# A change to a kernel

A Trainium2 kernel in raw Bass. Each change is traced through the code before it is run; then its result is given, and at the end why.

## The inputs

The reference program's inputs, by name, type and shape:

~~~text
x: float32 [2, 1024, 256]
ctx_1024: float32 [2, 77, 256]
L0_attn_g1: float32 [256]
L0_attn_Wq: float32 [1024, 256]
L0_attn_Wkv: float32 [128, 256]
L0_attn_Wout: float32 [256, 1024]
L0_attn_g2: float32 [256]
L0_xattn_W_q: float32 [256, 256]
L0_xattn_b_q: float32 [256]
L0_xattn_W_k: float32 [256, 256]
L0_xattn_b_k: float32 [256]
L0_xattn_W_v: float32 [256, 256]
L0_xattn_b_v: float32 [256]
L0_xattn_W_out: float32 [256, 256]
L0_xattn_b_out: float32 [256]
L0_ffn_w_router: float32 [256, 4]
L0_ffn_w_v: float32 [4, 256, 2048]
L0_ffn_w_proj: float32 [4, 1024, 256]
~~~

## The kernel

This version passes the check below. Parts that the changes do not touch are left out, as marked.

~~~python
from contextlib import ExitStack
import concourse.bass as bass
from concourse import mybir
F32 = mybir.dt.float32
F32R = mybir.dt.float32r
I32 = mybir.dt.int32
ACT = mybir.ActivationFunctionType
ALU = mybir.AluOpType
AX = mybir.AxisListType
P = 128
BATCH, SEQ, DIM = 2, 1024, 256
TOKENS = BATCH * SEQ
TILES = TOKENS // P
TPB = SEQ // P
CH = DIM // P
HEADS, DH = 16, 64
GROUPS = 4
HPG = HEADS // GROUPS
QKV = HEADS * DH + 2 * DH
NQ = 3
QB = QKV // NQ
HPB = QB // DH
CTX, CPAD = 77, 80
XH, XD = 16, 16
HK = XH * CPAD
HKC = HK // P
SB = 4 * CPAD
EXP, HID = 4, 1024
SORTED = TOKENS // P + EXP - 1
ROW = DIM + 1
EPS = 1e-5
SIM_SCALE = 16.0
NEG = -1e30
RING = 4
KV = TPB + 2
XS = 4
WB = 3
STAGES = [
# ... lines 39 to 41 left out
    ("xattn_out", 0, -3, 0.18), ("norm_x", 0, 2, 0.22), ("heads_out", 0, 0, 0.26),
    ("out_proj", 0, -1, 0.28), ("z_turn", 0, 2, 0.34),
# ... lines 44 to 47 left out
    ("qkv", 1, 2, 0.62), ("probs_sum", 0, -2, 0.65), ("qkv", 2, 2, 0.66), ("z2_norm", 0, -1, 0.68),
    ("qkv_squares", 0, 2, 0.72), ("heads_out", 2, 0, 0.76), ("qkv_sums", 0, 2, 0.78),
    ("probs_norm", 0, -2, 0.70),
]
READER = {
# ... lines 53 to 58 stand in the diff
LATER = {"pe": 0, "dve": 2, "act": 3, "pool": 3}
AT_THE_END = {"xattn_out": 0.50, "x2_logits": 0.64}
UNITS = 2 * EXP * CH
EARLY = [("weights_high", 0, TILES, 6), ("weights_high", 1, TILES, 6), ("weights_low", 0, TILES, 7),
# ... lines 63 to 66 left out
IDLE_POSITIONS = 8
MIN_POSITIONS = 8
FIRST_SLOT, LAST_SLOT = -2, TILES - 1 + 3
def plan_steps():
    steps, start = [], []
    for t in range(TILES):
        for g in range(GROUPS):
            start.append(len(steps))
            steps += [(t, g, j) for j in range(t % TPB + 1)]
    start.append(len(steps))
    return steps, start
# ... lines 78 to 83 stand in the diff
            ks = []
            most = len(own) - AHEAD
            for n, k in enumerate(own[:most]):
                ks += [k] + [None] * (max(most, MIN_POSITIONS - AHEAD) * (n + 1) // most - len(ks) - 1)
            ks += own[most:]
        else:
            ks = [None] * IDLE_POSITIONS
        here = [[] for _ in ks]
        placed = []
        for name, part, shift, at in STAGES:
            n = int(at * len(ks))
            if name == "heads_out" and shift == 0 and 0 <= slot < TILES:
                n = max(n, ks.index(start[GROUPS * slot + part + 1] - 1) + 1)
            if slot > TILES and name in AT_THE_END:
                at = AT_THE_END[name]
                n = int(at * len(ks))
            placed.append((n, at, name, part, slot + shift))
# ... lines 101 to 132 stand in the diff
    N_SIDE = len(freed)
    x_rows = x.rearrange("(t p) d -> p t d", p=P)
    with ExitStack() as keep:
        def sem(name):
            return keep.enter_context(nc.semaphore(name))
        def sb(ctx, name, shape, dt=F32):
            return ctx.enter_context(nc.sbuf_tensor(name, shape, dt))
# ... lines 140 to 146 left out
        xall = sb(keep, "xall", [P, TILES, ROW])
        ident = sb(keep, "ident", [P, P])
        half = sb(keep, "half", [P, HEADS + 2])
        logits = sb(keep, "logits", [P, TILES, EXP])
        pos_i = sb(keep, "pos_i", [P, TILES], I32)
        expert_i = sb(keep, "expert_i", [P, SORTED + 1], I32)
        tri = sb(keep, "tri", [P, P])
        ones = sb(keep, "ones", [P, P])
# ... lines 155 to 160 stand in the diff
        wq2 = sb(temp, "wq2", [P, CH, DIM])
        wo2 = sb(temp, "wo2", [P, CH, DIM])
        ctxs = sb(temp, "ctxs", [P, CH, BATCH * CTX])
        bcol = sb(temp, "bcol", [P, 3, CH])
        bqb = sb(temp, "bqb", [P, CH, P])
        kvT = sb(temp, "kvT", [P, 4, BATCH, CPAD])
        own = sb(temp, "own", [P, 8, CPAD])
        kbd = sb(temp, "kbd", [P, CH, 8, CPAD])
        vbd = sb(temp, "vbd", [P, CH, 8, CPAD])
        braw = sb(temp, "braw", [P, HK])
        bhi = sb(temp, "bhi", [P, HK], F32R)
# ... lines 172 to 209 stand in the diff
        onT = sb(early, "onT", [P, HEADS * DH // P, P])
        st2 = sb(early, "st2", [P, 6])
        mv2 = sb(early, "mv2", [P, LN, 2])
        ri2 = sb(early, "ri2", [P, LN, 1])
# ... lines 214 to 219 left out
        sc = sb(early, "sc", [P, XH, CPAD])
        sm = sb(early, "sm", [P, XH])
        rsm = sb(early, "rsm", [P, XH])
        pT = sb(early, "pT", [P, HKC, P])
# ... lines 224 to 257 left out
        W = [keep.enter_context(nc.psum_tensor(f"W{n}", [P, 512], F32)) for n in range(WB)]
        HT = [W[2], S[2]]
        sorted_rows = nc.dram_tensor("sorted_rows", [SORTED * P, ROW], F32, kind="Internal").ap()
        x_in = [sem(f"x_in{b}") for b in range(BATCH)]
        w_in = sem("w_in")
        wk_in = sem("wk_in")
        wo_in = sem("wo_in")
        rows_in = sem("rows_in")
        consts = sem("consts")
        spread = sem("spread")
        dconst = sem("dconst")
        wq_scaled = sem("wq_scaled")
        side_ready = sem("side_ready")
        act_freed = sem("act_freed")
        dve_freed = sem("dve_freed")
        own_ok = sem("own_ok")
        bd_ready = sem("bd_ready")
# ... lines 275 to 280 stand in the diff
        z_ready = sem("z_ready")
        sq_ready = sem("sq_ready")
        ss_ready = sem("ss_ready")
        ssc_ready = sem("ssc_ready")
# ... lines 285 to 345 left out
        def freed_wait(eng, job):
            if job >= WB:
                who, n = freed[job - WB]
                eng.wait_ge(act_freed if who == "act" else dve_freed, n)
# ... lines 350 to 354 left out
        def program(engine):
            for n in range(len(positions) + LATER[engine]):
                k = positions[n] if n < len(positions) else None
                m = n - LATER[engine]
                yield k, side[m] if m >= 0 else []
        def freed_count(name, part, t):
            return freed[job_of[name, part, t]][1]
        def job_count(name, part, t):
# ... lines 363 to 377 stand in the diff
                sp.dma_start(sorted_rows[n * P:(n + 1) * P, :], pad_row[:]).then_inc(pad_out, 16)
            sp.wait_ge(pv_done, N_STEPS)
            sp.wait_ge(v_ready, 2 * TILES)
            for n in range(UNITS):
                e, c, a = n // (2 * CH), n // 2 % CH, n % 2
                if n >= RAW:
                    sp.wait_ge(wlo_ready, n - RAW + 1)
                sp.dma_start(raw[:, n % RAW, :], w_v[e, c * P:(c + 1) * P, a * HID:(a + 1) * HID])\
                    .then_inc(raw_in[n % RAW], 16)
                if RAW <= n + 1 < RAW + EXP:
                    e = n + 1 - RAW
                    sp.dma_start(wps[:, e], w_proj[e].rearrange("(c p) n -> p c n", p=P)).then_inc(ffn_w, 16)
            sp.wait_ge(scattered, 16 * TILES)
            for n in range(SORTED):
                if n >= XS:
                    sp.wait_ge(stored[(n - XS) % 2], 16 * ((n - XS) // 2 + 1))
                sp.dma_start(xs[:, n % XS, :], sorted_rows[n * P:(n + 1) * P, :]).then_inc(xs_in[n % XS], 16)
        @block.gpsimd
        def _(pool):
# ... lines 397 to 403 left out
            nc.gpsimd.memset(g2b[0:1, 0:1], 0.0).then_inc(consts, 1)
            pool.wait_ge(consts, 8)
            nc.gpsimd.affine_select(out=ident[:], in_=ident[:], compare_op=ALU.not_equal, fill=1.0, base=0,
                                    pattern=[[-1, P]], channel_multiplier=1).then_inc(consts, 1)
            nc.gpsimd.affine_select(out=tri[:], in_=tri[:], compare_op=ALU.is_gt, fill=0.0, base=0,
                                    pattern=[[1, P]], channel_multiplier=-1).then_inc(consts, 1)
            nc.gpsimd.affine_select(out=own[:], in_=own[:], compare_op=ALU.is_ge, fill=0.0, base=0,
                                    pattern=[[-XD, 8], [0, CPAD]], channel_multiplier=1).then_inc(own_ok, 1)
            for n in range(2):
                nc.gpsimd.affine_select(out=rowm[:, n:n + 1], in_=rowm[:, n:n + 1], compare_op=ALU.not_equal,
                                        fill=1.0, base=-n, pattern=[[0, 1]], channel_multiplier=1).then_inc(consts, 1)
            pool.wait_ge(own_ok, 1)
            nc.gpsimd.affine_select(out=own[:], in_=own[:], compare_op=ALU.is_ge, fill=0.0, base=XD - 1,
                                    pattern=[[XD, 8], [0, CPAD]], channel_multiplier=-1).then_inc(own_ok, 1)
            nc.gpsimd.iota(xall[:, :, DIM:ROW].bitcast(I32), pattern=[[P, TILES], [0, 1]], base=0,
                           channel_multiplier=1).then_inc(consts, 1)
            nc.gpsimd.iota(pad_row[:, DIM:ROW].bitcast(I32), pattern=[[0, 1]], base=TOKENS,
                           channel_multiplier=0).then_inc(consts, 1)
            pool.dma_start(g2b[0:1, :], g2.rearrange("(a n) -> a n", a=1)).then_inc(rows_in, 16)
# ... lines 423 to 435 stand in the diff
                n_root += 1
                pool.wait_ge(ln_step, n_root)
                if n_root > LN:
                    pool.wait_ge(ln_step, n_root)
                nc.gpsimd.tensor_tensor(rs2[:, n_root % LN, :], ri2[:, n_root % LN, :], half[:, 0:1], ALU.pow).then_inc(ln_root, 1)
            for k, stages in program("pool"):
                if k is not None and steps[k][2] == steps[k][0] % TPB:
                    pool.wait_ge(p_ready, k + 1)
                    blk = pr[:, k % RING, :].rearrange("p (h q) -> p h q", h=HPG)
                    nc.gpsimd.affine_select(out=blk, in_=blk, compare_op=ALU.is_ge, fill=0.0, base=0,
                                            pattern=[[0, HPG], [1, P]], channel_multiplier=-1).then_inc(masked, 1)
                for name, part, t, job in stages:
                    if name == "qkv_sums":
# ... lines 449 to 451 left out
                        nc.gpsimd.tensor_tensor(rn[:, 0:HEADS + 1], ssc[:, 0:HEADS + 1], half[:, 0:HEADS + 1],
                                                ALU.pow).then_inc(rn_ready, 1)
# ... lines 454 to 486 left out
            for t in range(TILES):
                pool.indirect_dma_start(out=sorted_rows, out_offset=bass.IndirectOffsetOnAxis(ap=pos_i[:, t:t + 1], axis=0),
                                        in_=xall[:, t, :], in_offset=None).then_inc(scattered, 16)
            for n in range(SORTED):
                pool.wait_ge(f_step, n + 1)
                nc.gpsimd.tensor_tensor(frs[:], fri[:], half[:, 0:1], ALU.pow).then_inc(f_root, 1)
# ... lines 493 to 499 left out
        def _(act):
            def carry_off(G_):
                act.wait_ge(pv_done, group_start[G_ + 1])
                if G_ >= 2:
                    act.wait_ge(rl_ready, G_ - 1)
                nc.scalar.copy(oT[0:DH + 1, G_ % 2, :], O[G_ % 2][0:DH + 1, :]).then_inc(ot_ready, 1)
            def weights_high(n):
                act.wait_ge(raw_in[n % RAW], 16 * (n // RAW + 1))
# ... lines 508 to 532 stand in the diff
                        .then_inc(p_ready, 1)
                if 0 <= n - AHEAD < len(positions) and positions[n - AHEAD] in group_end:
                    carry_off(group_end[positions[n - AHEAD]])
                for name, part, t, job in stages:
                    if name == "z_turn":
                        act.wait_ge(side_ready, job + 1)
                        if t >= 1:
                            act.wait_ge(side_ready, job_count("qkv", 2, t - 1))
                        nc.scalar.copy(zT[:].rearrange("p c n -> p (c n)"), W[job % WB][:, 0:DIM]).then_inc(act_freed, 1)
                    elif name == "qkv":
                        act.wait_ge(side_ready, job + 1)
# ... lines 544 to 546 left out
                        nc.scalar.copy(qraw[:, part * QB:(part + 1) * QB], W[job % WB][:, 0:QB]).then_inc(act_freed, 1)
                    elif name == "qkv_squares":
                        act.wait_ge(act_freed, freed_count("qkv", 2, t))
# ... lines 550 to 559 left out
                    elif name == "q_turn" and part in (0, 2):
# ... lines 561 to 563 left out
                        nc.scalar.copy(qT[t % 2][:, 4 * part:4 * part + 4, :].rearrange("p h q -> p (h q)"),
                                       W[job % WB][:]).then_inc(act_freed, 1)
                    elif name == "q_turn" and part == 4:
                        act.wait_ge(side_ready, job + 1)
                        if t >= KV:
                            act.wait_ge(s_ready, group_start[GROUPS * TPB * ((t - KV) // TPB + 1)])
                        nc.scalar.copy(kT[:, t % KV].rearrange("p a k -> p (a k)"), W[job % WB][:, 0:2 * P])\
                            .then_inc(act_freed, 1)
                    elif name == "out_turn":
                        act.wait_ge(side_ready, job + 1)
                        if t >= 1 and part == 0:
                            act.wait_ge(side_ready, job_count("out_proj", 0, t - 1))
                        nc.scalar.copy(onT[:, 4 * part:4 * part + 4, :].rearrange("p c q -> p (c q)"), W[job % WB][:])\
                            .then_inc(act_freed, 1)
                    elif name == "z2_turn":
                        act.wait_ge(side_ready, job + 1)
                        if t >= 1:
                            act.wait_ge(side_ready, job_count("scores", 3, t - 1))
                        nc.scalar.copy(z2T[:].rearrange("p c n -> p (c n)"), W[job % WB][:, 0:DIM]).then_inc(act_freed, 1)
# ... lines 583 to 588 stand in the diff
                        act.wait_ge(side_ready, job + 1)
                        if t >= 1 and part == 0:
                            act.wait_ge(side_ready, job_count("xattn_out", 0, t - 1))
                        c = min(4, HKC - 4 * part)
                        nc.scalar.copy(pT[:, 4 * part:4 * part + c, :].rearrange("p c q -> p (c q)"),
                                       W[job % WB][:, 0:c * P]).then_inc(act_freed, 1)
            act.wait_ge(act_freed, max(n for e, n in freed if e == "act"))
# ... lines 596 to 600 left out
            nc.scalar.activation(warm[:], half[:, 0:1], ACT.Silu)
# ... lines 602 to 627 left out
        def _(dve):
# ... lines 629 to 636 left out
            def root_of(src):
# ... lines 638 to 640 left out
                own_step(nc.vector.bn_stats(st2[:], src))
# ... lines 642 to 644 left out
                nc.vector.tensor_scalar(ri2[:, n, :], mv2[:, n, 1:2], EPS, None, ALU.add).then_inc(ln_step, 1)
            def normed(out_, src):
# ... lines 647 to 649 left out
                return nc.vector.tensor_scalar(out_, src, mv2[:, n_used % LN, 0:1], rs2[:, n_used % LN, :],
                                               ALU.subtract, ALU.mult)
            def weights_low(n):
                dve.wait_ge(whi_ready, n + 1)
                nc.vector.tensor_tensor(whl[:, n, 1, :], raw[:, n % RAW, :], whl[:, n, 0, :].bitcast(F32),
                                        ALU.subtract).then_inc(wlo_ready, 1)
            nc.vector.memset(floor[:, 0:HEADS], 3.90625e-27).then_inc(dconst, 1)
            nc.vector.memset(floor[:, HEADS:HEADS + 2], 1e-24).then_inc(dconst, 1)
            nc.vector.memset(rn[:], 1.0).then_inc(dconst, 1)
# ... lines 659 to 664 stand in the diff
            for t in range(TILES):
                dve.wait_ge(stats_ok, t + 1)
                nc.vector.bn_aggr(mv[:, t, :], stat[:, t, :]).then_inc(stats_ok, 1)
            dve.wait_ge(stats_ok, 2 * TILES)
            nc.vector.tensor_scalar(rin[:], mv[:, :, 1], 1.0 + EPS, EPS * EPS, ALU.mult, ALU.add).then_inc(stats_in, 1)
# ... lines 670 to 712 stand in the diff
                    t, _, j = steps[k]
                    if j == t % TPB:
                        diag += 1
                        dve.wait_ge(masked, diag)
                    else:
                        dve.wait_ge(p_ready, k + 1)
                    if k >= RING:
                        dve.wait_ge(pv_done, k - RING + 1)
                    nc.vector.tensor_copy(ph[:, k % RING, :], pr[:, k % RING, :]).then_inc(ph_ready, 1)
                    dve.wait_ge(ph_ready, k + 1)
# ... lines 723 to 729 stand in the diff
                                                ALU.subtract, ALU.mult).then_inc(z_ready, 1)
                    elif name == "qkv_sums":
                        dve.wait_ge(sq_ready, t + 1)
                        if t >= 1:
                            dve.wait_ge(ssc_ready, t)
                        nc.vector.tensor_reduce(ss[:], sq[:].rearrange("p (h d) -> p h d", d=DH), AX.X, ALU.add)\
# ... lines 736 to 739 left out
                        nc.vector.tensor_tensor(ssc[:], ss[:], floor[:], ALU.max).then_inc(ssc_ready, 1)
                    elif name == "q_norm":
# ... lines 742 to 745 left out
                        nc.vector.tensor_tensor(qn[:], qraw[:].rearrange("p (h d) -> p h d", d=DH),
                                                rn[:].unsqueeze(2).broadcast_to([P, HEADS + 2, DH]), ALU.mult)\
# ... lines 748 to 765 left out
                    elif name == "heads_out":
                        dve.wait_ge(side_ready, job + 1)
                        src = W[job % WB][:, 0:HPG * (DH + 1)].rearrange("p (h d) -> p h d", d=DH + 1)
# ... lines 769 to 796 left out
                    elif name == "scores":
# ... lines 798 to 800 left out
                        src = W[job % WB][:, 0:SB].rearrange("p (h k) -> p h k", k=CPAD)
# ... lines 802 to 856 left out
            while d < TILES:
                src, dst = sums
                if 2 * d == TILES:
                    dst = base[:, 1:TILES + 1, :]
# ... lines 861 to 892 left out
            def norm_rows(n):
                src = xs[:, n % XS, 0:DIM]
# ... lines 895 to 907 left out
            def add_rows(n):
# ... lines 909 to 911 left out
                nc.vector.tensor_tensor(res[:, n % 2, :], xs[:, n % XS, 0:DIM], W[1][:, 0:DIM], ALU.add)\
# ... lines 913 to 915 left out
            for n in range(SORTED):
                if n + 1 < SORTED:
                    norm_rows(n + 1)
                for c in range(2):
                    dve.wait_ge(gate_ready, 2 * n + c + 1)
                    dve.wait_ge(up_ready, 2 * n + 2)
                    nc.vector.tensor_tensor(gate[:, n % 2, c * 512:(c + 1) * 512], gate[:, n % 2, c * 512:(c + 1) * 512],
                                            O[c][:], ALU.mult).then_inc(h_ready, 1)
                if n + 1 < SORTED:
                    rows_low(n + 1)
                if n >= 1:
                    add_rows(n - 1)
            add_rows(SORTED - 1)
        @block.tensor
# ... lines 930 to 965 stand in the diff
                    pe.wait_ge(p_ready, k - AHEAD + 1)
                if g == 0 and j == 0:
                    pe.wait_ge(act_freed, freed_count("q_turn", 4, t))
                    pe.wait_ge(dve_freed, freed_count("q_turn", 3, t))
                ks = (t - t % TPB + j) % KV
                q = qT[t % 2][:, HPG * g:HPG * (g + 1), :].rearrange("p h q -> p (h q)")
                nc.tensor.matmul(S[k % AHEAD][:], kT[:, ks, 0, :], q, start=True, stop=False)
                nc.tensor.matmul(S[k % AHEAD][:], kT[:, ks, 1, :], q, start=False, stop=True).then_inc(s_ready, 1)
            def values_of(k):
                t, g, j = steps[k]
                G_ = GROUPS * t + g
                o = O[G_ % 2][0:DH + 1, :]
                if j == 0:
# ... lines 979 to 984 stand in the diff
                pe.wait_ge(ph_ready, k + 1)
                nc.tensor.matmul(o, vhi[:, vs, 0:DH + 1], ph[:, k % RING, :], start=j == 0, stop=False)
                nc.tensor.matmul(o, vlo[:, vs, 0:DH + 1], ph[:, k % RING, :], start=False, stop=False)
                pe.wait_ge(pl_ready, k + 1)
                nc.tensor.matmul(o, vhi[:, vs, 0:DH + 1], pl[:, k % RING, :], start=False, stop=last).then_inc(pv_done, 1)
            for k, stages in program("pe"):
                if k == 0:
                    for n in range(AHEAD):
                        scores_of(n)
                if k is not None:
                    values_of(k)
                    if k + AHEAD < N_STEPS:
# ... lines 997 to 1009 stand in the diff
                            mm = nc.tensor.matmul(W[job % WB][:, 0:QB], zT[:, c, :], wqkv[:, c, part * QB:(part + 1) * QB],
                                                  start=c == 0, stop=c == CH - 1)
                        mm.then_inc(side_ready, 1)
                    elif name == "q_turn":
                        pe.wait_ge(qlo_ready, t + 1)
                        pe.wait_ge(kdup_ready, 2 * (t + 1))
                        freed_wait(pe, job)
                        for h in range(4 if part < 4 else 2):
                            src = qhl[:, 4 * part + h].bitcast(F32) if part < 4 else kdup[:, h]
                            mm = nc.tensor.transpose(W[job % WB][:, h * P:(h + 1) * P], src.rearrange("p a d -> p (a d)"),
                                                     ident[:])
                        mm.then_inc(side_ready, 1)
                    elif name == "heads_out":
                        pe.wait_ge(ot_ready, GROUPS * t + part + 1)
                        freed_wait(pe, job)
                        for h in range(HPG):
                            mm = nc.tensor.transpose(W[job % WB][:, h * (DH + 1):(h + 1) * (DH + 1)],
                                                     oT[0:DH + 1, (GROUPS * t + part) % 2, h * P:(h + 1) * P],
                                                     ident[0:DH + 1, 0:DH + 1])
                        mm.then_inc(side_ready, 1)
                    elif name == "out_turn":
                        pe.wait_ge(dve_freed, freed_count("heads_out", 3, t))
                        freed_wait(pe, job)
                        for c in range(4):
                            mm = nc.tensor.transpose(W[job % WB][:, c * P:(c + 1) * P],
# ... lines 1035 to 1040 stand in the diff
                            mm = nc.tensor.matmul(W[job % WB][:, 0:DIM], onT[:, c, :], wout[:, c, :], start=c == 0, stop=c == 7)
                        mm.then_inc(side_ready, 1)
                    elif name == "z2_turn":
                        pe.wait_ge(z2_ready, t + 1)
                        freed_wait(pe, job)
                        for c in range(CH):
# ... lines 1047 to 1052 stand in the diff
                        nc.tensor.matmul(w, pick[:], BI[b][:, part * SB:(part + 1) * SB], start=True, stop=False)
                        for c in range(CH):
                            mm = nc.tensor.matmul(w, z2T[:, c, :], G[b][:, c, part * SB:(part + 1) * SB],
                                                  start=False, stop=c == CH - 1)
                        mm.then_inc(side_ready, 1)
                    elif name == "probs_turn":
                        pe.wait_ge(pn_ready, t + 1)
                        pn = sc[:].rearrange("p h k -> p (h k)")
                        freed_wait(pe, job)
                        for c in range(4 * part, min(4 * part + 4, HKC)):
                            mm = nc.tensor.transpose(W[job % WB][:, (c - 4 * part) * P:(c - 4 * part + 1) * P],
                                                     pn[:, c * P:(c + 1) * P], ident[:])
                        mm.then_inc(side_ready, 1)
                    elif name == "xattn_out":
                        pe.wait_ge(act_freed, freed_count("probs_turn", 2, t))
                        pe.wait_ge(dve_freed, freed_count("probs_turn", 1, t))
                        freed_wait(pe, job)
                        for c in range(HKC):
                            mm = nc.tensor.matmul(W[job % WB][:, 0:DIM], pT[:, c, :], VP[b][:, c, :], start=c == 0, stop=c == HKC - 1)
# ... lines 1072 to 1081 left out
            def turn_rows(n):
# ... lines 1083 to 1085 left out
                for c in range(CH):
                    mm = nc.tensor.transpose(W[0][:, c * P:(c + 1) * P], fz[:, c * P:(c + 1) * P], ident[:])
                mm.then_inc(f_turn, 1)
            def up(n):
# ... lines 1090 to 1093 left out
                for part, banks in ((0, S[0:2]), (1, O)):
                    for q in range(2):
                        if n >= 1:
                            pe.wait_ge(gate_ready if part == 0 else h_ready, 2 * (n - 1) + q + 1)
                        for m, (rows, lo, c) in enumerate(passes):
                            at = expert * (CH * 2 * 2 * HID) + ((2 * c + part) * 2 * HID + lo * HID + q * 512)
                            mm = nc.tensor.matmul(banks[q][:], rows[:, c, :], flat[:, bass.ds(at, 512)],
# ... lines 1101 to 1103 left out
            def turn_hidden(n):
                pe.wait_ge(h_ready, 2 * n + 2)
                for q in range(2):
                    if n >= 1:
                        pe.wait_ge(hT_ready, 2 * (n - 1) + q + 1)
                    for c in range(4):
                        mm = nc.tensor.transpose(HT[q][:, c * P:(c + 1) * P],
                                                 gate[:, n % 2, (4 * q + c) * P:(4 * q + c + 1) * P], ident[:])
                    mm.then_inc(h_turned, 1)
            def down(n, expert):
# ... lines 1114 to 1116 left out
                for c in range(HID // P):
                    if c % 4 == 0:
                        pe.wait_ge(hT_ready, 2 * n + c // 4 + 1)
                    at = expert * (HID // P * DIM) + c * DIM
                    mm = nc.tensor.matmul(W[1][:, 0:DIM], hT[:, c, :], flat[:, bass.ds(at, DIM)],
# ... lines 1122 to 1137 left out
def kernel(**inputs):
# ... lines 1139 to 1142 left out
    wqkv = np.concatenate([i["L0_attn_Wq"], i["L0_attn_Wkv"]], axis=0)
# ... lines 1144 to 1170 left out
~~~

## The check

Each version is built for the chip and then run in the instruction-level simulator with its race detector on. The run must end, and the outputs must be finite and agree with the reference within bounds. A version can fail by a data race, a semaphore race, a deadlock, NaN or inf, wrong values, a read of memory that it has not written, or a refusal by the build. The simulator fills memory that was never written with NaN and refuses most reads of bytes that still belong to an earlier tile. The race detector takes semaphore waits and drains, with what follows from them, as order. Queue order serves between TensorE's matmuls and transposes, except in the row-tile case below; on another engine it does not order a compute instruction's write after an earlier compute instruction's read, whatever the distance. It also counts as data races, when nothing orders them, two engines on one PSUM bank and 32-partition quadrant, reads included; two matmuls from different row tiles of one tiling mode into one bank and quadrant; and two Pool instructions in which different Q7 cores both read or both write the same 16 partitions, the cores being counted from each operand's start partition. A wait on an engine's compute instruction covers its earlier compute instructions. Most reads of SBUF or PSUM bytes last written under another tensor's name are refused, padding included.

## Change 1, to the kernel above

~~~diff
--- before.py
+++ after.py
@@ -53,6 +53,7 @@
     "z_turn": ["act"], "qkv": ["act"] * 3, "q_turn": ["act", "dve", "act", "dve", "act"],
     "heads_out": ["dve"] * 4, "out_turn": ["act"] * 2, "out_proj": ["dve"], "z2_turn": ["act"],
     "scores": ["dve"] * 4, "probs_turn": ["act", "dve", "act"], "xattn_out": ["dve"],
+    "g": ["act"] * 4 * CH, "bias": ["act"] * 4, "v": ["act"] * HKC,
 }
 LN = 4
 AHEAD = 3
@@ -78,6 +79,13 @@
 def plan_side(start, freed):
     positions, side = [], []
     counts = {e: sum(1 for q, _ in freed if q == e) for e in ("act", "dve")}
+    def fill(name, part):
+        if name not in READER:
+            return None
+        e = READER[name][part]
+        counts[e] += 1
+        freed.append((e, counts[e]))
+        return len(freed) - 1
     for slot in range(FIRST_SLOT, LAST_SLOT + 1):
         if 0 <= slot < TILES:
             own = range(start[GROUPS * slot], start[GROUPS * (slot + 1)])
@@ -101,32 +109,28 @@
         for n, at, name, part, t in sorted(placed):
             if not 0 <= t < TILES:
                 continue
-            job = None
-            if name in READER:
-                e = READER[name][part]
-                counts[e] += 1
-                job = len(freed)
-                freed.append((e, counts[e]))
-            here[n].append((name, part, t, job))
+            here[n].append((name, part, t))
         for name, n, its_slot, at in EARLY:
             if slot == its_slot:
-                here[at].append((name, n, TILES, None))
+                here[at].append((name, n, TILES))
+        if slot < 0:
+            b = slot - FIRST_SLOT
+            if b > 0:
+                here[0] += [("bias_rows", 0, b - 1), ("blocks", 0, b)]
+            jobs = [("g", n, b) for n in range(4 * CH)] + [("bias", n, b) for n in range(4)] + \
+                   [("v", n, b) for n in range(HKC)]
+            for n, stage in enumerate(jobs):
+                here[b + n * (len(ks) - b) // len(jobs)].append(stage)
+            if b == BATCH - 1:
+                here[-3].append(("bias_rows", 0, b))
         positions += ks
-        side += here
+        side += [[(name, part, t, fill(name, part)) for name, part, t in stages] for stages in here]
     return positions, side
 def build(nc, x, wqkv_t, wout_t, g1, g2, ctx_t, xwq, xwk_t, xwv_t, xwout_t, biases, xbout,
           wr_t, w_v, w_proj, out):
     steps, group_start = plan_steps()
     N_STEPS = len(steps)
-    setup = [("kv", m) for m in range(4)]
-    for b in range(BATCH):
-        setup += [("g", b, c, n) for c in range(CH) for n in range(4)]
-        setup += [("bias", b, n) for n in range(4)]
-        setup += [("v", b, n) for n in range(HKC)]
-    freed = []
-    for s in setup:
-        e = "dve" if s[0] == "kv" else "act"
-        freed.append((e, 1 + sum(1 for q, _ in freed if q == e)))
+    freed = [("dve", m + 1) for m in range(2 * CH)]
     positions, side = plan_side(group_start, freed)
     group_end = {group_start[n + 1] - 1: n for n in range(len(group_start) - 1)}
     job_of = {(name, part, t): job for here in side for name, part, t, job in here}
@@ -155,6 +159,39 @@
         pad_row = sb(keep, "pad_row", [P, ROW])
         idnum = sb(keep, "idnum", [P, TILES], I32)
         early = ExitStack()
+        z = [sb(early, f"z{n}", [P, DIM]) for n in range(2)]
+        zT = sb(early, "zT", [P, CH, P])
+        sq = sb(early, "sq", [P, QKV])
+        qraw = sb(early, "qraw", [P, QKV])
+        ss = sb(early, "ss", [P, HEADS + 2])
+        ssc = sb(early, "ssc", [P, HEADS + 2])
+        qn = sb(early, "qn", [P, HEADS + 2, DH])
+        qhl = sb(early, "qhl", [P, HEADS + 2, 2, DH], F32R)
+        kdup = sb(early, "kdup", [P, 2, 2, DH])
+        qT = [sb(early, f"qT{n}", [P, HEADS, P], F32R) for n in range(2)]
+        kT = sb(early, "kT", [P, KV, 2, P], F32R)
+        vhi = sb(early, "vhi", [P, KV, DH + 2], F32R)
+        vlo = sb(early, "vlo", [P, KV, DH + 2], F32R)
+        wqkv = sb(early, "wqkv", [P, CH, QKV])
+        G, BI, VP = [None] * BATCH, [None] * BATCH, [None] * BATCH
+        def folded(b):
+            G[b] = sb(early, f"G{b}", [P, CH, HK])
+            BI[b] = sb(early, f"BI{b}", [P, HK], F32R)
+            VP[b] = sb(early, f"VP{b}", [P, HKC, DIM])
+        folded(0)
+        folded(1)
+        wout = sb(early, "wout", [P, HEADS * DH // P, DIM])
+        g1c = sb(early, "g1c", [P, CH])
+        g2b = sb(early, "g2b", [P, DIM])
+        boutb = sb(early, "boutb", [P, DIM])
+        wrb = sb(early, "wrb", [P, EXP, DIM])
+        pick = sb(early, "pick", [P, P], F32R)
+        stat = sb(early, "stat", [P, TILES, 6])
+        mv = sb(early, "mv", [P, TILES, 2])
+        rin = sb(early, "rin", [P, TILES])
+        rstd = sb(early, "rstd", [P, TILES])
+        floor = sb(early, "floor", [P, HEADS + 2])
+        rn = sb(early, "rn", [P, HEADS + 2])
         temp = ExitStack()
         wk = sb(temp, "wk", [P, CH, DIM])
         wv = sb(temp, "wv", [P, CH, DIM])
@@ -172,38 +209,9 @@
         blo = sb(temp, "blo", [P, HK])
         rowm = sb(temp, "rowm", [P, 2])
         temp.close()
-        z = [sb(early, f"z{n}", [P, DIM]) for n in range(2)]
-        zT = sb(early, "zT", [P, CH, P])
-        sq = sb(early, "sq", [P, QKV])
-        qraw = sb(early, "qraw", [P, QKV])
-        ss = sb(early, "ss", [P, HEADS + 2])
-        ssc = sb(early, "ssc", [P, HEADS + 2])
-        qn = sb(early, "qn", [P, HEADS + 2, DH])
-        qhl = sb(early, "qhl", [P, HEADS + 2, 2, DH], F32R)
-        kdup = sb(early, "kdup", [P, 2, 2, DH])
-        qT = [sb(early, f"qT{n}", [P, HEADS, P], F32R) for n in range(2)]
-        kT = sb(early, "kT", [P, KV, 2, P], F32R)
-        vhi = sb(early, "vhi", [P, KV, DH + 2], F32R)
-        vlo = sb(early, "vlo", [P, KV, DH + 2], F32R)
         pr = sb(early, "pr", [P, RING, HPG * P])
         ph = sb(early, "ph", [P, RING, HPG * P], F32R)
         pl = sb(early, "pl", [P, RING, HPG * P], F32R)
-        wqkv = sb(early, "wqkv", [P, CH, QKV])
-        wout = sb(early, "wout", [P, HEADS * DH // P, DIM])
-        g1c = sb(early, "g1c", [P, CH])
-        g2b = sb(early, "g2b", [P, DIM])
-        boutb = sb(early, "boutb", [P, DIM])
-        wrb = sb(early, "wrb", [P, EXP, DIM])
-        G = [sb(early, f"G{b}", [P, CH, HK]) for b in range(BATCH)]
-        BI = [sb(early, f"BI{b}", [P, HK], F32R) for b in range(BATCH)]
-        VP = [sb(early, f"VP{b}", [P, HKC, DIM]) for b in range(BATCH)]
-        pick = sb(early, "pick", [P, P], F32R)
-        stat = sb(early, "stat", [P, TILES, 6])
-        mv = sb(early, "mv", [P, TILES, 2])
-        rin = sb(early, "rin", [P, TILES])
-        rstd = sb(early, "rstd", [P, TILES])
-        floor = sb(early, "floor", [P, HEADS + 2])
-        rn = sb(early, "rn", [P, HEADS + 2])
         oT = sb(early, "oT", [P, 2, HPG * P])
         rl = sb(early, "rl", [P, HPG])
         on = [sb(early, f"on{n}", [P, HEADS * DH]) for n in range(2)]
@@ -275,6 +283,7 @@
         bd_used = sem("bd_used")
         braw_ready = sem("braw_ready")
         bias_step = sem("bias_step")
+        pick_ready = sem("pick_ready")
         stats_ok = sem("stats_ok")
         stats_in = sem("stats_in")
         rstd_ok = sem("rstd_ok")
@@ -363,15 +372,15 @@
             return job_of[name, part, t] + 1
         @block.sync
         def _(sp):
-            for b in range(BATCH):
-                sp.dma_start(xall[:, b * TPB:(b + 1) * TPB, 0:DIM], x_rows[:, b * TPB:(b + 1) * TPB, :])\
-                    .then_inc(x_in[b], 16)
             sp.dma_start(wk[:], xwk_t.rearrange("(c p) n -> p c n", p=P)).then_inc(wk_in, 16)
             sp.dma_start(wv[:], xwv_t.rearrange("(c p) n -> p c n", p=P)).then_inc(wk_in, 16)
             sp.dma_start(ctxs[:], ctx_t.rearrange("(c p) n -> p c n", p=P)).then_inc(wk_in, 16)
             sp.dma_start(bcol[:], biases).then_inc(wk_in, 16)
             sp.dma_start(wq2[:], xwq.rearrange("(c p) n -> p c n", p=P)).then_inc(wk_in, 16)
             sp.dma_start(wo2[:], xwout_t.rearrange("(c p) n -> p c n", p=P)).then_inc(wk_in, 16)
+            for b in range(BATCH):
+                sp.dma_start(xall[:, b * TPB:(b + 1) * TPB, 0:DIM], x_rows[:, b * TPB:(b + 1) * TPB, :])\
+                    .then_inc(x_in[b], 16)
             sp.dma_start(wout[:], wout_t.rearrange("(c p) n -> p c n", p=P)).then_inc(wo_in, 16)
             sp.wait_ge(consts, 14)
             for n in range(SORTED):
@@ -423,13 +432,13 @@
             pool.dma_start(boutb[0:1, :], xbout.rearrange("(a n) -> a n", a=1)).then_inc(rows_in, 16)
             pool.dma_start(wrb[0:1, :, :], wr_t.rearrange("(a e) n -> a e n", a=1)).then_inc(rows_in, 16)
             pool.wait_ge(consts, 14)
+            pool.wait_ge(stats_in, 1)
+            nc.gpsimd.tensor_tensor(rstd[:], rin[:], half[:, 0:TILES], ALU.pow).then_inc(rstd_ok, 1)
             pool.wait_ge(rows_in, 48)
             nc.gpsimd.partition_broadcast(g2b[:], g2b[0:1, :]).then_inc(spread, 1)
             nc.gpsimd.partition_broadcast(boutb[:], boutb[0:1, :]).then_inc(spread, 1)
             nc.gpsimd.partition_broadcast(wrb[:].rearrange("p e n -> p (e n)"),
                                           wrb[0:1].rearrange("p e n -> p (e n)")).then_inc(spread, 1)
-            pool.wait_ge(stats_in, 1)
-            nc.gpsimd.tensor_tensor(rstd[:], rin[:], half[:, 0:TILES], ALU.pow).then_inc(rstd_ok, 1)
             n_root = 0
             def root():
                 nonlocal n_root
@@ -508,25 +517,11 @@
                 nc.scalar.copy(whl[:, n, 0, :], raw[:, n % RAW, :]).then_inc(whi_ready, 1)
             act.dma_start(wqkv[:], wqkv_t.rearrange("(c p) n -> p c n", p=P)).then_inc(w_in, 16)
             act.dma_start(g1c[:], g1).then_inc(w_in, 16)
-            for job, s in enumerate(setup):
-                if s[0] == "kv":
-                    continue
-                act.wait_ge(side_ready, job + 1)
-                w = W[job % WB]
-                if s[0] == "g":
-                    _, b, c, n = s
-                    nc.scalar.copy(G[b][:, c, n * SB:(n + 1) * SB], w[:, 0:SB]).then_inc(act_freed, 1)
-                elif s[0] == "bias":
-                    _, b, n = s
-                    if b > 0 and n == 0:
-                        act.wait_ge(bias_step, 5 * b)
-                    nc.scalar.copy(braw[:, n * SB:(n + 1) * SB], w[:, 0:SB]).then_inc(act_freed, 1)
-                else:
-                    _, b, n = s
-                    nc.scalar.copy(VP[b][:, n, :], w[:, 0:DIM]).then_inc(act_freed, 1)
             for n, (k, stages) in enumerate(program("act")):
                 if k is not None:
                     act.wait_ge(s_ready, k + 1)
+                    if k == 0:
+                        act.wait_ge(bias_step, 5 * BATCH)
                     if k >= RING:
                         act.wait_ge(pl_ready, k - RING + 1)
                     nc.scalar.activation(pr[:, k % RING, :], S[k % AHEAD][:], ACT.Exp, scale=SIM_SCALE)\
@@ -583,6 +578,18 @@
                     elif name == "probs_exp":
                         act.wait_ge(sc_ready, t + 1)
                         nc.scalar.activation(sc[:], sc[:], ACT.Exp).then_inc(pe_ready, 1)
+                    elif name == "g":
+                        act.wait_ge(side_ready, job + 1)
+                        nc.scalar.copy(G[t][:, part // 4, part % 4 * SB:(part % 4 + 1) * SB], W[job % WB][:, 0:SB])\
+                            .then_inc(act_freed, 1)
+                    elif name == "bias":
+                        act.wait_ge(side_ready, job + 1)
+                        if t > 0 and part == 0:
+                            act.wait_ge(bias_step, 5 * t)
+                        nc.scalar.copy(braw[:, part * SB:(part + 1) * SB], W[job % WB][:, 0:SB]).then_inc(act_freed, 1)
+                    elif name == "v":
+                        act.wait_ge(side_ready, job + 1)
+                        nc.scalar.copy(VP[t][:, part, :], W[job % WB][:, 0:DIM]).then_inc(act_freed, 1)
                     elif name == "weights_high":
                         weights_high(part)
                     elif name == "probs_turn" and part != 1:
@@ -659,6 +666,26 @@
             nc.vector.memset(kvT[:], 0.0).then_inc(dconst, 1)
             nc.vector.memset(braw[:], 0.0).then_inc(dconst, 1)
             dve.wait_ge(dconst, 5)
+            dve.wait_ge(wk_in, 16 * 6)
+            for m in range(CH):
+                nc.vector.tensor_copy(bqb[:, m, :], bcol[:, 0, m:m + 1].broadcast_to([P, P])).then_inc(bd_ready, 1)
+            for m in range(4):
+                dve.wait_ge(side_ready, m + 1)
+                src = W[m % WB][:, 0:BATCH * CTX].rearrange("p (b k) -> p b k", b=BATCH)
+                nc.vector.tensor_scalar(kvT[:, m, :, 0:CTX], src, bcol[:, 1 + m // CH, m % CH:m % CH + 1],
+                                        0.25 if m < CH else 1.0, ALU.add, ALU.mult).then_inc(dve_freed, 1)
+            dve.wait_ge(dve_freed, 4)
+            dve.wait_ge(own_ok, 2)
+            dve.wait_ge(consts, 14)
+            def blocks(b):
+                for m in range(CH):
+                    for dst, src in ((kbd, m), (vbd, CH + m)):
+                        nc.vector.tensor_tensor(dst[:, m], own[:], kvT[:, src, b, :].unsqueeze(1).broadcast_to([P, 8, CPAD]),
+                                                ALU.mult).then_inc(bd_ready, 1)
+            blocks(0)
+            nc.vector.memset(vhi[:, :, DH:DH + 2].bitcast(F32), 1.0).then_inc(dconst, 1)
+            nc.vector.memset(vlo[:, :, DH:DH + 2].bitcast(F32), 0.0).then_inc(dconst, 1)
+            nc.vector.tensor_scalar(pick[:], ones[:], rowm[:, 0:1], rowm[:, 1:2], ALU.mult, ALU.add).then_inc(pick_ready, 1)
             for t in range(TILES):
                 dve.wait_ge(x_in[t // TPB], 16)
                 nc.vector.bn_stats(stat[:, t, :], xall[:, t, 0:DIM]).then_inc(stats_ok, 1)
@@ -670,43 +697,6 @@
             dve.wait_ge(w_in, 32)
             for c in range(CH):
                 nc.vector.tensor_scalar(wqkv[:, c, :], wqkv[:, c, :], g1c[:, c:c + 1], None, ALU.mult).then_inc(wq_scaled, 1)
-            dve.wait_ge(wk_in, 16 * 6)
-            for m in range(CH):
-                nc.vector.tensor_copy(bqb[:, m, :], bcol[:, 0, m:m + 1].broadcast_to([P, P])).then_inc(bd_ready, 1)
-            for m in range(4):
-                dve.wait_ge(side_ready, m + 1)
-                src = W[m % WB][:, 0:BATCH * CTX].rearrange("p (b k) -> p b k", b=BATCH)
-                nc.vector.tensor_scalar(kvT[:, m, :, 0:CTX], src, bcol[:, 1 + m // CH, m % CH:m % CH + 1],
-                                        0.25 if m < CH else 1.0, ALU.add, ALU.mult).then_inc(dve_freed, 1)
-            dve.wait_ge(dve_freed, 4)
-            dve.wait_ge(own_ok, 2)
-            dve.wait_ge(consts, 14)
-            for b in range(BATCH):
-                if b > 0:
-                    dve.wait_ge(side_ready, 4 + 22 * b)
-                for m in range(CH):
-                    for dst, src in ((kbd, m), (vbd, CH + m)):
-                        nc.vector.tensor_tensor(dst[:, m], own[:], kvT[:, src, b, :].unsqueeze(1).broadcast_to([P, 8, CPAD]),
-                                                ALU.mult).then_inc(bd_ready, 1)
-                dve.wait_ge(act_freed, 22 * b + 12)
-                pads = braw[:].rearrange("p (h k) -> p h k", k=CPAD)[:, :, CTX:CPAD]
-                nc.vector.memset(pads, NEG).then_inc(bias_step, 1)
-                dve.wait_ge(bias_step, 5 * b + 1)
-                nc.vector.tensor_copy(bhi[:], braw[:]).then_inc(bias_step, 1)
-                dve.wait_ge(bias_step, 5 * b + 2)
-                nc.vector.tensor_tensor(blo[:], braw[:], bhi[:].bitcast(F32), ALU.subtract).then_inc(bias_step, 1)
-                dve.wait_ge(bias_step, 5 * b + 3)
-                nc.vector.tensor_scalar(blo[:], blo[:], rowm[:, 1:2], None, ALU.mult).then_inc(bias_step, 1)
-                dve.wait_ge(bias_step, 5 * b + 4)
-                nc.vector.scalar_tensor_tensor(out=BI[b][:], in0=bhi[:].bitcast(F32), scalar=rowm[:, 0:1], in1=blo[:],
-                                               op0=ALU.mult, op1=ALU.add).then_inc(bias_step, 1)
-            nc.vector.tensor_scalar(pick[:], ones[:], rowm[:, 0:1], rowm[:, 1:2], ALU.mult, ALU.add).then_inc(bias_step, 1)
-            dve.wait_ge(bias_step, 5 * BATCH + 1)
-            dve.wait_ge(side_ready, len(setup))
-            dve.wait_ge(act_freed, len(setup) - 4)
-            nc.vector.memset(vhi[:, :, DH:DH + 2].bitcast(F32), 1.0).then_inc(dconst, 1)
-            nc.vector.memset(vlo[:, :, DH:DH + 2].bitcast(F32), 0.0).then_inc(dconst, 1)
-            dve.wait_ge(rstd_ok, 1)
             diag = 0
             for k, stages in program("dve"):
                 if k is not None:
@@ -723,7 +713,25 @@
                     nc.vector.tensor_tensor(pl[:, k % RING, :], pr[:, k % RING, :], ph[:, k % RING, :].bitcast(F32),
                                             ALU.subtract).then_inc(pl_ready, 1)
                 for name, part, t, job in stages:
-                    if name == "norm_x":
+                    if name == "blocks":
+                        dve.wait_ge(side_ready, job_count("v", HKC - 1, t - 1))
+                        blocks(t)
+                    elif name == "bias_rows":
+                        dve.wait_ge(act_freed, freed_count("bias", 3, t))
+                        pads = braw[:].rearrange("p (h k) -> p h k", k=CPAD)[:, :, CTX:CPAD]
+                        nc.vector.memset(pads, NEG).then_inc(bias_step, 1)
+                        dve.wait_ge(bias_step, 5 * t + 1)
+                        nc.vector.tensor_copy(bhi[:], braw[:]).then_inc(bias_step, 1)
+                        dve.wait_ge(bias_step, 5 * t + 2)
+                        nc.vector.tensor_tensor(blo[:], braw[:], bhi[:].bitcast(F32), ALU.subtract).then_inc(bias_step, 1)
+                        dve.wait_ge(bias_step, 5 * t + 3)
+                        nc.vector.tensor_scalar(blo[:], blo[:], rowm[:, 1:2], None, ALU.mult).then_inc(bias_step, 1)
+                        dve.wait_ge(bias_step, 5 * t + 4)
+                        nc.vector.scalar_tensor_tensor(out=BI[t][:], in0=bhi[:].bitcast(F32), scalar=rowm[:, 0:1],
+                                                       in1=blo[:], op0=ALU.mult, op1=ALU.add).then_inc(bias_step, 1)
+                    elif name == "norm_x":
+                        if t == 0:
+                            dve.wait_ge(rstd_ok, 1)
                         if t >= 2:
                             dve.wait_ge(side_ready, job_count("z_turn", 0, t - 2))
                         nc.vector.tensor_scalar(z[t % 2][:], xall[:, t, 0:DIM], mv[:, t, 0:1], rstd[:, t:t + 1],
@@ -930,36 +938,13 @@
         def _(pe):
             pe.wait_ge(wk_in, 16 * 6)
             pe.wait_ge(consts, 14)
-            for job, s in enumerate(setup):
-                freed_wait(pe, job)
-                w = W[job % WB]
-                if s[0] == "kv":
-                    m = s[1]
-                    wt = wk if m < CH else wv
-                    for c in range(CH):
-                        mm = nc.tensor.matmul(w[:, 0:BATCH * CTX], wt[:, c, (m % CH) * P:(m % CH + 1) * P], ctxs[:, c, :],
-                                              start=c == 0, stop=c == CH - 1)
-                elif s[0] == "g":
-                    _, b, c, n = s
-                    pe.wait_ge(bd_ready, 2 + 4 * (b + 1))
-                    mm = nc.tensor.matmul(w[:, 0:SB], wq2[:, n // 2, c * P:(c + 1) * P],
-                                          kbd[:, n // 2, 4 * (n % 2):4 * (n % 2) + 4, :].rearrange("p h k -> p (h k)"),
-                                          start=True, stop=True)
-                elif s[0] == "bias":
-                    _, b, n = s
-                    mm = nc.tensor.matmul(w[:, 0:SB], bqb[:, n // 2, :],
-                                          kbd[:, n // 2, 4 * (n % 2):4 * (n % 2) + 4, :].rearrange("p h k -> p (h k)"),
-                                          start=True, stop=True)
-                else:
-                    _, b, n = s
-                    m, cc = n // 5, n % 5
-                    mm = nc.tensor.matmul(w[:, 0:DIM], vbd[:, m].rearrange("p h k -> p (h k)")[:, cc * P:(cc + 1) * P],
-                                          wo2[:, m, :], start=True, stop=True)
+            for m in range(2 * CH):
+                freed_wait(pe, m)
+                wt = wk if m < CH else wv
+                for c in range(CH):
+                    mm = nc.tensor.matmul(W[m % WB][:, 0:BATCH * CTX], wt[:, c, (m % CH) * P:(m % CH + 1) * P], ctxs[:, c, :],
+                                          start=c == 0, stop=c == CH - 1)
                 mm.then_inc(side_ready, 1)
-            pe.wait_ge(wq_scaled, CH)
-            pe.wait_ge(wo_in, 16)
-            pe.wait_ge(dconst, 7)
-            pe.wait_ge(bias_step, 5 * BATCH + 1)
             def scores_of(k):
                 t, g, j = steps[k]
                 if k >= AHEAD:
@@ -979,6 +964,7 @@
                     if G_ >= 2:
                         pe.wait_ge(ot_ready, G_ - 1)
                     if g == 0:
+                        pe.wait_ge(dconst, 7)
                         pe.wait_ge(v_ready, 2 * (t + 1))
                 vs = (t - t % TPB + j) % KV
                 last = j == t % TPB
@@ -997,13 +983,27 @@
                         scores_of(k + AHEAD)
                 for name, part, t, job in stages:
                     b = t // TPB
-                    if name == "z_turn":
+                    if name in ("g", "bias"):
+                        pe.wait_ge(bd_ready, CH + 2 * CH * (t + 1))
+                        freed_wait(pe, job)
+                        m, half_ = part % 4 // 2, part % 2
+                        lhsT = wq2[:, m, part // 4 * P:(part // 4 + 1) * P] if name == "g" else bqb[:, m, :]
+                        nc.tensor.matmul(W[job % WB][:, 0:SB], lhsT,
+                                         kbd[:, m, 4 * half_:4 * half_ + 4, :].rearrange("p h k -> p (h k)"),
+                                         start=True, stop=True).then_inc(side_ready, 1)
+                    elif name == "v":
+                        freed_wait(pe, job)
+                        m, cc = part // 5, part % 5
+                        nc.tensor.matmul(W[job % WB][:, 0:DIM], vbd[:, m].rearrange("p h k -> p (h k)")[:, cc * P:(cc + 1) * P],
+                                         wo2[:, m, :], start=True, stop=True).then_inc(side_ready, 1)
+                    elif name == "z_turn":
                         pe.wait_ge(z_ready, t + 1)
                         freed_wait(pe, job)
                         for c in range(CH):
                             mm = nc.tensor.transpose(W[job % WB][:, c * P:(c + 1) * P], z[t % 2][:, c * P:(c + 1) * P], ident[:])
                         mm.then_inc(side_ready, 1)
                     elif name == "qkv":
+                        pe.wait_ge(wq_scaled, CH)
                         pe.wait_ge(act_freed, freed_count("z_turn", 0, t))
                         freed_wait(pe, job)
                         for c in range(CH):
@@ -1035,6 +1035,7 @@
                                                      on[t % 2][:, (4 * part + c) * P:(4 * part + c + 1) * P], ident[:])
                         mm.then_inc(side_ready, 1)
                     elif name == "out_proj":
+                        pe.wait_ge(wo_in, 16)
                         pe.wait_ge(act_freed, freed_count("out_turn", 1, t))
                         freed_wait(pe, job)
                         for c in range(8):
@@ -1047,6 +1048,8 @@
                             mm = nc.tensor.transpose(W[job % WB][:, c * P:(c + 1) * P], z2[:, c * P:(c + 1) * P], ident[:])
                         mm.then_inc(side_ready, 1)
                     elif name == "scores":
+                        pe.wait_ge(pick_ready, 1)
+                        pe.wait_ge(bias_step, 5 * (b + 1))
                         pe.wait_ge(act_freed, freed_count("z2_turn", 0, t))
                         freed_wait(pe, job)
                         w = W[job % WB][:, 0:SB]
~~~

### Trace

1. The hunks, in order.
 - READER gains "g" (8 parts), "bias" (4) and "v" (HKC = 1280/128 = 10), all read by ACT.
 - plan_side numbers jobs through fill() after each slot's lists are built. In slots -2 and -1 it inserts the 22 setup jobs per batch, plus "blocks" and "bias_rows". `freed` starts with 4 DVE entries.
 - SBUF order: z to rn move ahead of temp, so pr, ph, pl, oT, on, onT and later tensors now overlie temp.
 - A new semaphore pick_ready; the SP loads are reordered; Pool computes rstd before the broadcasts.
 - ACT's setup loop becomes stages, with `bias_step, 5 * BATCH` waited at k == 0.
 - DVE's setup moves before the statistics, and its batch work becomes stages.
 - PE keeps the kv jobs in front. The rest become stages, and the closing waits spread to their users.

2. Overlay. pr is 4·512·4 = 8192 bytes and lies on wk, wv, wq2 and wo2 (2048 each). ph takes the next 8192 (ctxs to part of kbd), and pl takes kbd and vbd. Can the first exp overwrite weights still being read? It waits `act.wait_ge(s_ready, k + 1)`, and the PE score matmuls follow every g, bias and v matmul. A wait on that matmul covers the earlier ones. The added bias_step ≥ 10 covers DVE's reads of kbd-era tensors, braw, bhi and blo. The overlay is ordered.

3. Semaphore counts. bd_ready gets 2 from bqb, 4 from blocks(0) and 4 from blocks(1). PE asks CH + 2·CH·(t+1) = 6 and then 10. These agree. bias_step gets 5 per batch, and ACT's first bias copy of batch 1 asks 5, which is right. dconst reaches 5 before the kv work and 7 after the vhi and vlo memsets, matching values_of's wait.

4. Removed waits. PE's wq_scaled, wo_in, dconst and bias_step waits reappear in "qkv", "out_proj", values_of and "scores". DVE's rstd_ok wait moved to norm_x at t == 0. Pool's rstd needs only stats_in and consts, so no cycle appears there.

5. Placement of batch 0 (slot -2, positions 0..7): job n lands at n·8//22. Bias n = 8..11 lands at 2, 3, 3, 4, and v n = 12..21 at 4..7. bias_rows(0) and blocks(1) sit at position 8, and DVE (LATER 2) runs them at iteration 10. The first g of batch 1 is at 8+1 = 9; PE stalls there for blocks(1), whose own wait is for v 9 of batch 0 at position 7. PE issues that earlier, with banks that ACT frees up to iteration 10 for position 7. ACT meets no exp before iteration 16, so this part moves.

6. Placement of batch 1 (slot -1, positions 8..15): job n lands at 8 + 1 + n·7//22. For v, with n as the list index:
 - n = 12: 84//22 = 3, position 12.
 - n = 13, 14, 15: 91, 98, 105 over 22 = 4, position 13.
 - n = 16, 17, 18: 5, position 14.
 - n = 19, 20, 21: 133, 140, 147 over 22 = 6, position 15.
 bias (n = 8..11) lands at 11, 11, 12, 12. ACT frees those at iterations 14 and 15, and DVE runs bias_rows(1) (position 13) at iteration 15. So the bias_step wait at k == 0 closes, provided PE gets that far.

7. Where does k = 0 fall? Slot 0 has own = 0..3 and most = 4 - 3 = 1, so ks = [0, None×4, 1, 2, 3]. Two idle slots of 8 come first, so positions[16] = 0.

8. Does ACT free the banks of positions 13..15 in time? `LATER = {"pe": 0, "dve": 2, "act": 3, ...}` and `m = n - LATER[engine]` give ACT side[12] at iteration 15. At iteration 16 it yields k = 0 with side[13]. The body runs `act.wait_ge(s_ready, k + 1)` and the exp before `for name, part, t, job in stages`. So the copies of side[13], side[14] and side[15] (iterations 16, 17 and 18) all stand behind s_ready ≥ 1.

9. Who raises s_ready to 1? Only scores_of(0), issued under `if k == 0` in PE's iteration 16, after all stages of side[15]. There is no earlier issue: the AHEAD lead exists only from k = 0 on.

10. Does PE reach iteration 16? Each W job runs `freed_wait(pe, job)`, which waits for job - 3 (WB = 3). The three last v jobs of position 15 are consecutive at the end of here[15], since the setup jobs are appended after the placed and EARLY stages. Call them J, J+1, J+2. J+2 waits for job J-1. If no other W job is in position 15, J-1 is the v with n = 18 in position 14, copied by ACT at iteration 17, behind the exp. If a regular job lies between, it is in position 15. Its reader is ACT at iteration 18 or DVE at iteration 17, and DVE at iteration 16 waits for `masked` of k = 0, which needs that same exp. Every case blocks.

11. The stall likely comes earlier. "qkv" part 2 at 0.66 is at int(5.28) = 5, position 13, for t = 1. The v with n = 16 waits for n = 13 when no regular job intervenes, itself copied by ACT at iteration 16. The left-out STAGES lines only shift which v stalls first; step 10 does not depend on them.

12. Could the old code meet the same cycle? There the setup jobs ran in loops of their own before the program, on both PE and ACT, so the 9 copies at positions 13..15 did not exist. Only the few regular jobs there had to fit the three banks.

13. Weighing. The overlay, counts and moved waits hold where printed. The cycle is PE at a batch-1 v waiting for act_freed, ACT at exp k = 0 waiting for s_ready, and s_ready waiting for PE past those v jobs. It holds on every schedule and precedes any attention output. No data race was found before it. The forecast is a hang before the first score step.

Verdict before the run: it deadlocks (chance of passing: 4 in 100).

### Result

The version deadlocked.

~~~text
DeadlockException: Deadlock detected!
simulate(): machine quiescent with 36 timeline(s) still parked — deadlock:
  Core 0: PE waits for ACT, ACT waits for PE.
  Core 0: PE is stuck at I-7002 (Matmult, kernel.py:997): act_freed (Sem111) is 45 and must be >= 46. ACT I-974 (TensorCopy, 
~~~

## Trying a fix

Steps 8 to 11 found it. Line 997 is the "v" matmul; `act_freed` 45 fits ACT halted after side[12], and 46 is likely "qkv" part 2 of t = 1, at position 13. The message is cut within ACT's I-974. Batch 1's jobs must end by position 12.

~~~diff
--- before.py
+++ after.py
@@ -121,5 +121,5 @@
                    [("v", n, b) for n in range(HKC)]
             for n, stage in enumerate(jobs):
-                here[b + n * (len(ks) - b) // len(jobs)].append(stage)
+                here[b + n * (len(ks) - b - b * LATER["act"]) // len(jobs)].append(stage)
             if b == BATCH - 1:
                 here[-3].append(("bias_rows", 0, b))
~~~

Batch 1's job n moves to position 9 + n·4//22, at most 12, which ACT copies by iteration 15, before exp k = 0. Biases land at 10 and 11, ahead of `bias_rows` at 13. Batch 0 and the counts of step 3 stay. Positions 13 to 15 keep only regular jobs, as in the passing version. The remaining risk is a fault after the first score step, in the overlay or a moved wait, which the hang hid. Chance of passing: 83 in 100.

The patched version passed the check.

The pass confirms that batch 1's jobs, ending at position 12, no longer hold PE short of `scores_of(0)`; no chip ran it. It cures the cycle and gives up spread: 22 jobs share four positions instead of seven. "must end by position 12" is too strict: three banks let PE pass a few uncopied jobs. The try's reading of 46 rests partly on left-out `STAGES` lines. The moved waits were not tested alone.

## Why change 1 failed

The rule comes from the code: PE may run at most three W jobs ahead of their readers, so what a lagging reader still owes at its first wait on the main loop has to fit the ring. Before the change, setup ran in loops ahead of `program`. A chip would hang too: the Trainium skill's debugging page lists unsatisfiable semaphore waits as a cause of hangs.

The trace in hindsight. Steps 8 to 10 decided it, and they hold.

Step 11 misplaces the first stall. The v with n = 16 does wait for n = 13 when no regular job intervenes, but `qkv` part 2, which that step itself puts at position 13, precedes n = 13, so n = 15 already waits for its copy, three jobs back. The count fits: 22 batch-0 copies, 13 batch-1 copies through position 12 and 10 regular ones make 45, though the 10 rests partly on left-out `STAGES` lines, as does which v stalls first, here and in step 11.

The failing run could not test the overlay of step 2, since it hung before the first exp. The patched version ran through it and passed.

To carry over. When a prologue loop is moved into a software-pipelined schedule whose engines lag by different amounts, count the jobs in the last lagging positions against the banks in the ring. Check that the slowest reader can drain all but the last ring's worth of them before its first blocking wait on the main loop.
